# A change to a kernel

A Trainium2 kernel in raw Bass. Each change is traced through the code before it is run; then its result is given, and at the end why.

## The inputs

From the reference program:

~~~python
kernel_name = 'mk_hybrid_d1_jaxref_r8_27d63e'
~~~

The reference program's inputs, by name, type and shape:

~~~text
L0_attn_a_x: float32 [1, 2048, 128]
L0_attn_a_qkv_w: float32 [384, 128]
L0_attn_a_qkv_b: float32 [384]
L0_attn_a_proj_w: float32 [128, 128]
L0_attn_a_proj_b: float32 [128]
L0_attn_b_w_qkv: float32 [384, 128]
L0_attn_b_w_proj: float32 [128, 128]
L0_attn_b_b_proj: float32 [128]
L0_ffn_W_r: float32 [128, 128]
L0_ffn_W_k: float32 [128, 128]
L0_ffn_W_v: float32 [128, 128]
L0_ffn_mu_r: float32 [128]
L0_ffn_mu_k: float32 [128]
~~~

## The kernel

This version passes the check below. Parts that the changes do not touch are left out, as marked.

~~~python
from contextlib import ExitStack
import concourse.bass as bass
from concourse import mybir
ALU = mybir.AluOpType
ACT = mybir.ActivationFunctionType
AX = mybir.AxisListType
F32 = mybir.dt.float32
BF16 = mybir.dt.bfloat16
P = 128
N = 2048
C = 128
H = 16
D = C // H
NT = N // P
CHUNKS = 4
TPC = NT // CHUNKS
CW = N // CHUNKS
QUADS = 4
HQ = H // QUADS
QW = CW // 2
UT = TPC // 2
UNITS = CHUNKS * QUADS * 2
STEPS = NT // 2
TOTAL = UNITS * STEPS
LN_EPS = 1e-5
Z_EPS = 2.0 ** -23
SCALE = float(D) ** -0.5
SL = 64
S_MAX = 32
S_C = 40
SCORE_BANKS = 3
PROBS = 12
LEAD = STEPS + 3
LAG = 2
SUMS_STEP = 2
STORE_SUMS_STEP = LAG - 1
LATE_PE = {7: [("ht", 0)], 8: [("ht", 1)], 9: [("rk", 0)], 10: [("v", 0), ("ht", 2)], 11: [("rk", 1)], 12: [("v", 1)],
           13: [("ht3", 0), ("rk", 2)], 14: [("v", 2)]}
LATE_ACT = {7: [("ht", 0)], 8: [("ht", 1)], 9: [("gate", 0)], 10: [("ht", 2)], 11: [("gate", 1)],
            13: [("ht3", 0), ("gate", 2)]}
LATE_DVE = {5: [("stats", 4), ("apply", 4)], 6: [("stats", 5), ("apply", 5)],
# ... lines 42 to 44 left out
NORMS = [(0, i) for i in range(CHUNKS)] + [(which, i) for which in (1, 2) for i in range(CHUNKS - 1)]
NORMS += [(1, CHUNKS - 1), (2, CHUNKS - 1)] + [(3, i) for i in range(CHUNKS)]
ACT_NORMS = (0, 3)
EARLY_HEADS = H // 2
B_PAIR = 0
B_RING = 4
B_OUT = 7
B_XT = 2
def xt_bank(i):
    return B_OUT if i == CHUNKS - 1 else B_XT + i % 2
B_K, B_Q, B_V = 4, 5, 6
B_HT, B_R, B_KV, B_CTX = 0, 1, 2, 3
B_Q3, B_LAST_HT, B_LAST_KV, B_LAST_R = 4, 5, 6, B_OUT
def ht_bank(which, i):
    return B_LAST_HT if i == CHUNKS - 1 or (which, i) == (2, CHUNKS - 2) else B_HT
def q3_bank(i):
    return B_HT if i == 0 else B_Q3
W_COLS = {}
for _name, _n in (("qkv", 3 * C), ("qkv_b", 3 * C), ("proj", C), ("proj_b", C), ("lin_qkv", 3 * C), ("lin_proj", C),
                  ("lin_proj_b", C), ("r", C), ("k", C), ("v", C), ("mu", 2)):
    W_COLS[_name] = (sum(n for _, n in W_COLS.values()), _n)
W_TOTAL = sum(n for _, n in W_COLS.values())
W_FIRST = 6 * C
K_COS, K_SIN, K_IDENT, K_BLOCK, K_TOTAL = 0, 64, 128, 256, 384
def chunk_of(n):
    return n // (2 * QUADS)
def quad_of(n):
    return 2 * (n // QUADS % 2) + n % 2
def half_of(n):
    return n // 2 % 2
def first_tile(n):
    return TPC * chunk_of(n) + UT * half_of(n)
def beside(n, s):
    if s == SUMS_STEP and n > 0 and n % QUADS == 0:
        return [("sums", n // QUADS - 1)]
    if n % (2 * QUADS) == 1 and n > 1 and s in (0, 2):
        return [("att" if s == 0 else "proj", n // (2 * QUADS))]
    return []
LAST_ITEM = ("att", CHUNKS)
def ring_places():
    keys = []
    for n in range(UNITS):
        for s in range(STEPS):
            keys += [("scores", n, s, h) for h in range(HQ)] + beside(n, s)
    return keys + [LAST_ITEM]
def build(nc, x_in, w_in, k_in, out):
    ctx = ExitStack()
    with ctx:
        def sb(name, shape, dt):
            return ctx.enter_context(nc.sbuf_tensor(name, shape, dt))
        def sem(name):
            return ctx.enter_context(nc.semaphore(name))
        ps = ctx.enter_context(nc.psum_tensor("ps", [P, 8, 512], F32))
# ... lines 98 to 102 left out
        stats = sb("stats", [P, TPC, 6], F32)
# ... lines 104 to 120 left out
        kn_raw = sb("kn_raw", [P, NT * H * SL // 2], F32)
# ... lines 122 to 137 left out
        proj = first_raw[:, 4640:5152]
        def wcol(name, a=0, b=None):
            at, n = W_COLS[name]
            return w[:, at + a:at + (n if b is None else b)]
        ident = kc[:, K_IDENT:K_IDENT + P]
# ... lines 143 to 145 left out
        ht1 = qn_raw[:, 0:N + 1]
# ... lines 147 to 158 left out
        xk = late[:, o:o + 1024].rearrange("p (b n) -> p b n", b=2)
        at3 = kn_raw[:, 0:1024].rearrange("p (b t c) -> p b t c", b=2, t=TPC)
        att3 = kn_raw[:, 1024:2048].rearrange("p (b n) -> p b n", b=2)
        zz = kn_raw[:, 2048:2048 + 2 * TPC * H].rearrange("p (a t h) -> p a t h", a=2, t=TPC)
        ctxm = kn_raw[:, 2200:2200 + C + H]
        ksum = kn_raw[:, 2400:2401]
        x_in_s = [sem(f"x_loaded{i}") for i in range(CHUNKS)]
        w1_s, w2_s, k_s = sem("first_weights_loaded"), sem("other_weights_loaded"), sem("constants_loaded")
        identb_s = sem("identb_ready")
        pads_s = sem("pads_ready")
        filler_s = sem("filler_ready")
        stats_s = sem("ln_stats_ready")
        pool_chain = sem("pool_chain")
# ... lines 172 to 174 left out
        ht_s = sem("ht_ready")
# ... lines 176 to 187 left out
        xb_s = sem("x_with_proj_bias")
        queries_s = [sem(f"queries_turned{b}") for b in range(2)]
        stacks_s = [sem(f"queries_with_max_turned{b}") for b in range(2)]
        kdma_s = [[sem(f"keys_turned{g}_{i}") for i in range(CHUNKS)] for g in (2, 3)]
# ... lines 192 to 204 left out
        x1_s = sem("x1_ready")
        late_s = sem("late_constants_ready")
        mix_s = sem("mixed_ready")
        r_s, kk_s, v_s = sem("r_ready"), sem("k_ready"), sem("v_ready")
        sg_s, kr_s = sem("gate_ready"), sem("relu_ready")
        ks_s = sem("square_ready")
        xf_s = sem("ffn_added")
# ... lines 212 to 214 left out
        ctxm_s = sem("context_masked")
        lo_s = sem("lin_out_ready")
        ln_s = sem("lin_out_scaled")
        lt_s = sem("lin_out_turned")
        lta_s = sem("lin_out_stored")
        lp_s = sem("lin_proj_ready")
        lx_s = sem("lin_added")
        out_s = sem("out_written")
        block = ctx.enter_context(nc.Block())
        start_keys = [("keys", 1, i) for i in range(CHUNKS)]
        RING0 = len(start_keys)
        place = {key: i for i, key in enumerate(start_keys + ring_places())}
        def ring(key, plus=1):
            return place[key] + plus
        def turned_by(n, first):
            return 16 * UT * sum(m % 2 == n % 2 for m in range(first, n + 1))
        def bank(key):
            return B_RING + place[key] % SCORE_BANKS
        @block.sync
        def _(sp):
# ... lines 235 to 241 left out
            sp.dma_start(w[:, W_FIRST:], w_in[:, W_FIRST:]).then_inc(w2_s, 16)
            def turn_queries(dst, done, n):
                g = quad_of(n)
                for t in range(UT):
                    rows = qn_rows[:, first_tile(n) + t, SL * HQ * g:SL * HQ * (g + 1)]
                    sp.dma_start_transpose(dst[:, n % 2, :, t * P:(t + 1) * P], rows).then_inc(done[n % 2], 16)
            def turn_other_keys(g, i):
                sp.wait_ge(late_split, i + 1)
                for t in range(i * TPC, (i + 1) * TPC):
                    rows = kn_rows[:, t, SL * HQ * g:SL * HQ * (g + 1)]
                    sp.dma_start_transpose(kb[:, 2 * g:2 * g + 2, t * P:(t + 1) * P], rows).then_inc(kdma_s[g - 2][i], 16)
            def queries_split(n):
                return chunk_of(n) + 2 if n >= QUADS else 1
# ... lines 255 to 267 left out
            for i in range(CHUNKS):
                sp.wait_ge(xf_s, CHUNKS + i + 1)
                sp.dma_start(ov[:, i * TPC:(i + 1) * TPC, :], x[:, i * TPC:(i + 1) * TPC, :]).then_inc(out_s, 16)
            sp.wait_ge(out_s, 16 * CHUNKS)
        @block.gpsimd
        def _(pool):
            links = [0]
            def link(ins):
                links[0] += 1
                ins.then_inc(pool_chain, 1)
                pool.wait_ge(pool_chain, links[0])
            def pads(raw):
                words = raw[:, :].rearrange("p (g s) -> p g s", s=SL // 2)
                pool.memset(words[:, :, S_MAX // 2:S_C // 2], 0.0)
                return pool.memset(words[:, :, (S_C + 16) // 2:], 0.0)
# ... lines 283 to 329 left out
            def split(z, to_, heads, first_slots, second_slots, third_slot):
                hs = slice(heads[0], heads[1])
                z = z.rearrange("p t (h d) -> p t h d", h=H)[:, :, hs]
                for slots in (first_slots, second_slots):
                    for at in slots:
                        ins = pool.tensor_copy(to_[:, :, hs, at:at + D], z)
                    link(ins)
                    part = to_[:, :, hs, slots[0]:slots[0] + D]
                    if slots is first_slots:
                        link(pool.tensor_tensor(z, z, part, ALU.subtract))
                return pool.tensor_tensor(to_[:, :, hs, third_slot:third_slot + D], z, part, ALU.subtract)
            def stack_q(i, heads=(0, H)):
                pool.wait_ge(q_taken, i + 1)
                rotate(qraw[:, i], i, 0, heads)
                split(qraw[:, i], qn[:, i * TPC:(i + 1) * TPC], heads, (0, 8, S_C), (16, 24),
                      S_C + 8).then_inc(q_split, 1)
            def stack_early_k(i):
                pool.wait_ge(k_taken, i + 1)
                rotate(kraw[:, i], i, 1, (0, EARLY_HEADS))
                pool.wait_ge(split_s, i)
                split(kraw[:, i], kn[:, i * TPC:(i + 1) * TPC], (0, EARLY_HEADS), (0,), (8,), S_C).then_inc(split_s, 1)
            def stack_other_k(i):
                heads = (EARLY_HEADS, H)
                rotate(kraw[:, i], i, 1, heads, add_bias=i > 0)
                k = kn[:, i * TPC:(i + 1) * TPC]
                link(split(kraw[:, i], k, heads, (0, 16), (8, 24), S_C))
                pool.tensor_copy(k[:, :, EARLY_HEADS:, S_C + 8:S_C + 8 + D],
                                 k[:, :, EARLY_HEADS:, 0:D]).then_inc(late_split, 1)
# ... lines 358 to 361 left out
            def add_value_bias(i):
                pool.wait_ge(v_taken, i + 1)
                for g in range(QUADS):
                    at = 16 * (g % 2)
                    v = vt[:, i * TPC:(i + 1) * TPC, HQ * g:HQ * g + HQ, at:at + D]
                    bias = wcol("qkv_b", 2 * C + 32 * g, 2 * C + 32 * g + 32).rearrange("p (h d) -> p h d", h=HQ)
                    ins = pool.tensor_tensor(v, v, bias.unsqueeze(1).broadcast_to([P, TPC, HQ, D]), ALU.add)
                ins.then_inc(values_s, 1)
            def lower(n, j):
                part = mpart[:, n % 2, :, :, j]
                link(pool.tensor_tensor(excess[:, :, :], part, negm[:, :, :], ALU.add))
                link(pool.tensor_scalar(excess[:, :, :], excess[:, :, :], 0.0, None, ALU.max))
                link(pool.tensor_tensor(negm[:, :, :], negm[:, :, :], excess[:, :, :], ALU.subtract))
            def begin_max(n):
                pool.wait_ge(pair_used, 2 * (n * STEPS + UT * (CHUNKS - 1)))
                link(pool.tensor_scalar(negm[:, :, :], mpart[:, n % 2, :, :, 0], -1.0, None, ALU.mult))
                for j in range(1, CHUNKS - 1):
                    lower(n, j)
            def put_max(n):
                q = quad_of(n)
                begin_max(n)
                pool.wait_ge(pair_used, 2 * (n + 1) * STEPS)
                lower(n, CHUNKS - 1)
                tiles = slice(first_tile(n), first_tile(n) + UT)
                slot = qn[:, tiles, HQ * q:HQ * q + HQ, S_MAX]
                link(pool.tensor_copy(slot, negm[:, :, :]))
                pool.tensor_tensor(qn[:, tiles, HQ * q:HQ * q + HQ, S_MAX + 1], negm[:, :, :], slot,
                                   ALU.subtract).then_inc(max_s, 1)
# ... lines 390 to 408 left out
            pb = wcol("proj_b").unsqueeze(1).broadcast_to([P, NT, C])
            pool.tensor_tensor(x[:, :, :], x[:, :, :], pb, ALU.add).then_inc(xb_s, 1)
            def scale_sums(m):
                pool.wait_ge(ring_used, ring(("sums", m)))
                v = turned.rearrange("p (t h b s) -> p t h b s", t=TPC, h=HQ, b=2)
                minus = negone[:, :].unsqueeze(1).unsqueeze(1).broadcast_to([P, TPC, HQ, 2])
                link(pool.tensor_tensor(rsum[:, :, :, :], v[:, :, :, :, D], minus, ALU.pow))
                for b in range(2):
                    at = 32 * (2 * (m % 2) + b)
                    ins = pool.tensor_tensor(attn[:, :, at:at + 32].rearrange("p t (h d) -> p t h d", h=HQ),
                                             v[:, :, :, b, 0:D],
                                             rsum[:, :, :, b].unsqueeze(3).broadcast_to([P, TPC, HQ, D]), ALU.mult)
                ins.then_inc(attn_s, 1)
            def add_proj(i):
                pool.wait_ge(ring_used, ring(("proj", i + 1)))
                pool.wait_ge(xb_s, 1)
                tiles = x[:, i * TPC:(i + 1) * TPC, :]
                pool.tensor_tensor(tiles, tiles, proj.rearrange("p (t c) -> p t c", t=TPC), ALU.add).then_inc(x1_s, 1)
            for n in range(UNITS):
                if CHUNKS + 3 <= n + 1 < UNITS:
                    put_max(n + 1)
                if n % QUADS == 0 and n > 0:
                    scale_sums(n // QUADS - 1)
                if n % (2 * QUADS) == 1 and n > 1:
                    add_proj(n // (2 * QUADS) - 1)
            for q in range(CHUNKS, 3 * CHUNKS):
                root(q)
            pool.wait_ge(xn_s, 3 * CHUNKS)
            pb = wcol("lin_proj_b").unsqueeze(1).broadcast_to([P, NT, C])
            pool.tensor_tensor(x[:, :, :], x[:, :, :], pb, ALU.add).then_inc(xb_s, 1)
            for q in range(3 * CHUNKS, 4 * CHUNKS):
                root(q)
        @block.scalar
        def _(act):
            def store_ht(q, dst, bank=B_OUT):
                act.wait_ge(xt_s, q + 1)
                act.activation(dst, ps[:, bank, :], ACT.Copy).then_inc(ht_s, 1)
            def apply_norm(q):
                i = NORMS[q][1]
                act.wait_ge(rstd_s, q + 1)
                if q == 1:
                    act.wait_ge(xn_s, 1)
                if q >= 2:
                    act.wait_ge(xt_s, q - 1)
                for t in range(TPC):
                    ins = act.activation(xn[:, q % 2, t, :], x[:, i * TPC + t, :], ACT.Identity,
                                         bias=shift[:, q % CHUNKS, t:t + 1], scale=rstd[:, q % CHUNKS, t:t + 1])
                ins.then_inc(xn_s, 1)
            def store_k(i):
                act.wait_ge(k_mm, i + 1)
                act.activation(kraw[:, i], ps[:, B_K, :].rearrange("p (t c) -> p t c", t=TPC),
                               ACT.Copy).then_inc(k_taken, 1)
            def store_q(i):
                act.wait_ge(q_mm, i + 1)
                act.activation(qraw[:, i], ps[:, B_Q, :].rearrange("p (t c) -> p t c", t=TPC),
                               ACT.Copy).then_inc(q_taken, 1)
            def store_v(i):
                act.wait_ge(v_mm, i + 1)
                act.wait_ge(zeros_s, 2)
                to = vt[:, i * TPC:(i + 1) * TPC, :, :].rearrange("p t (a b h) s -> p (t a) b h s", a=2, b=2)
                of = ps[:, B_V, :].rearrange("p (t b h d) -> p t b h d", b=2, h=HQ, d=D)
                for b in range(2):
                    ins = act.activation(to[:, :, b, :, 16 * b:16 * b + D], of[:, :, b], ACT.Copy)
                ins.then_inc(v_taken, 1)
            def repeats(i):
                act.wait_ge(split_s, i + 1)
                t = slice(i * TPC, (i + 1) * TPC)
                k = kn[:, t, 0:EARLY_HEADS, :]
                for to, of in ((16, 0), (24, 8), (S_C + 8, 0)):
                    last = act.activation(k[:, :, :, to:to + D], k[:, :, :, of:of + D], ACT.Copy)
                last.then_inc(dups_s, 1)
            def keys_of(bank, g, i):
                src = ps[:, bank, :].bitcast(BF16).rearrange("p (a n) -> p a n", a=2)
                return act.activation(kb[:, 2 * g:2 * g + 2, i * CW:(i + 1) * CW], src, ACT.Copy)
            def first_keys(i):
                act.wait_ge(kt_s, i + 1)
                keys_of(B_OUT, 0, i).then_inc(kt_used, 1)
            def first_queries():
                act.wait_ge(q0t_s, 1)
                src = ps[:, B_PAIR, 0:QW].bitcast(BF16).rearrange("p (a n) -> p a n", a=2)
                act.activation(qa[:, 0, :, :], src, ACT.Copy).then_inc(q0_s, 1)
            def first_ht(i):
                store_ht(i, ht0[:, 1 + i * CW:1 + (i + 1) * CW], xt_bank(i))
# ... lines 492 to 514 left out
            def next_keys(i):
                key = start_keys[i]
                act.wait_ge(ring_s, ring(key))
                keys_of(bank(key), *key[1:]).then_inc(ring_used, 1)
# ... lines 519 to 538 left out
            def store_sums(m):
                act.wait_ge(pv_s, (QUADS * m + QUADS) * STEPS)
                if m == 0:
                    for done in kdma_s[0] + kdma_s[1]:
                        act.wait_ge(done, 16 * TPC)
                act.activation(ot[:, m % 2, :], ps[:, B_OUT, :], ACT.Copy).then_inc(ot_s, 1)
            def step(n, kt):
                g = n * STEPS + kt
# ... lines 547 to 563 left out
                            late_ht(1 if job == "ht" else 2, i)
            def late_ht(norm, i):
                dst = ht0 if norm == 2 else ht1
                if (norm, i) == (1, 0):
                    act.wait_ge(stacks_s[(UNITS - 1) % 2], turned_by(UNITS - 1, 0))
                store_ht(NORMS.index((norm, i)), dst[:, 1 + i * CW:1 + (i + 1) * CW],
                         B_OUT if norm == 3 else ht_bank(norm, i))
            def gate_r(i):
                act.wait_ge(r_s, i + 1)
                if i >= 2:
                    act.wait_ge(xf_s, i - 1)
                act.activation(sg[:, i % 2, :], ps[:, B_R if i < CHUNKS - 1 else B_LAST_R, :], ACT.Tanh,
                               scale=0.5).then_inc(sg_s, 1)
            def store_q3(i):
                act.wait_ge(q3_s, i + 1)
                act.activation(qt[:, i * CW:(i + 1) * CW], ps[:, q3_bank(i), :], ACT.Relu).then_inc(q3a_s, 1)
            def store_kv3(i):
                if i >= 2:
                    act.wait_ge(ctx_s, i - 1)
                act.wait_ge(kv3_s, 2 * i + 1)
                act.activation(kn3[:, i % 2, :, :], ps[:, B_R, :].rearrange("p (t c) -> p t c", t=TPC), ACT.Relu)
                act.wait_ge(kv3_s, 2 * i + 2)
                act.activation(vn3[:, i % 2, :, 0:C], ps[:, B_KV, :].rearrange("p (t c) -> p t c", t=TPC),
                               ACT.Copy).then_inc(kv3a_s, 1)
            for n in range(UNITS):
                for kt in range(STEPS):
# ... lines 590 to 604 left out
            store_q3(CHUNKS - 1)
            def square(i):
                q = CHUNKS + i
                act.wait_ge(kk_s, q + 1)
                if i >= 1:
                    act.wait_ge(ks_s, q)
                act.activation(kr, ps[:, 1 + 3 * (i % 2), :], ACT.Relu).then_inc(kr_s, 1)
                act.wait_ge(kr_s, i + 1)
                act.wait_ge(v_s, q - 1)
                act.activation(ks[:, i % 2, :], kr, ACT.Square).then_inc(ks_s, 1)
            def gate(i):
                q = CHUNKS + i
                act.wait_ge(r_s, q + 1)
                act.wait_ge(xf_s, q - 1)
                act.activation(sg[:, i % 2, :], ps[:, 3 * (i % 2), :], ACT.Tanh, scale=0.5).then_inc(sg_s, 1)
            def store_att3(i):
                act.wait_ge(lt_s, i + 1)
                act.activation(att3[:, i % 2, :], ps[:, 4 + i % 2, :], ACT.Copy).then_inc(lta_s, 1)
            def last_norm(i):
                apply_norm(NORMS.index((3, i)))
            store_att3(0)
            store_att3(1)
            store_att3(2)
            last_norm(0)
            late_ht(3, 0)
            store_att3(3)
            last_norm(1)
            late_ht(3, 1)
            last_norm(2)
            late_ht(3, 2)
            last_norm(3)
            square(0)
            late_ht(3, 3)
            gate(0)
            for i in range(1, CHUNKS):
                square(i)
                gate(i)
        @block.tensor
        def _(pe):
            def keep_busy(count, bank=B_OUT):
                for _ in range(count):
                    pe.matmul(ps[:, bank, :], filler[:, 0:P], filler[:, :], start=True, stop=True)
# ... lines 647 to 649 left out
            pe.wait_ge(identb_s, 1)
            def turn_xn(q, bank=B_OUT, free=None):
                pe.wait_ge(xn_s, q + 1)
                free = q if free is None else free
                if free > 0:
                    pe.wait_ge(ht_s, free)
                for t in range(TPC):
                    last = pe.transpose(ps[:, bank, t * P:(t + 1) * P], xn[:, q % 2, t, :], ident)
                last.then_inc(xt_s, 1)
            def qkv(i, part):
                if part == 0:
                    pe.wait_ge(ht_s, i + 1)
                    if i == 0:
                        pe.wait_ge(w1_s, 16)
# ... lines 664 to 671 left out
            def turn_keys(bank, g, i):
                dst = ps[:, bank, :].bitcast(BF16)
                for a in range(2):
                    for t in range(TPC):
                        src = kn_rows[:, i * TPC + t, 2 * SL * (2 * g + a):2 * SL * (2 * g + a + 1)]
                        at = a * CW + t * P
                        last = pe.transpose(dst[:, at:at + P], src, identb[:, :])
                return last
            def first_keys(i):
                pe.wait_ge(dups_s, i + 1)
                if i == 0:
                    pe.wait_ge(pads_s, 1)
                else:
                    pe.wait_ge(kt_used, i)
                turn_keys(B_OUT, 0, i).then_inc(kt_s, 1)
            def first_queries():
                pe.wait_ge(q_split, 1)
                dst = ps[:, B_PAIR, :].bitcast(BF16)
                for a in range(2):
                    for t in range(UT):
                        at = a * QW + t * P
                        last = pe.transpose(dst[:, at:at + P], qn_rows[:, t, 2 * SL * a:2 * SL * (a + 1)], identb[:, :])
                last.then_inc(q0t_s, 1)
            def first_turn(i):
                turn_xn(i, xt_bank(i), i - 1)
# ... lines 697 to 709 left out
            def ring_free(key):
                if ring(key, 1 - SCORE_BANKS) > 0:
                    pe.wait_ge(ring_used, ring(key, 1 - SCORE_BANKS))
            def max_scores(g, pr):
                n, s = divmod(g, STEPS)
                j, t = divmod(s, UT)
                if n in (QUADS, QUADS + 1) and t == 0 and pr == 0:
                    pe.wait_ge(kdma_s[n - QUADS][j], 16 * TPC)
                if g > 0:
                    pe.wait_ge(pair_used, 2 * g - 1 + pr)
                for odd in range(2):
                    rows = slice(SL * odd, SL * odd + SL)
                    last = pe.matmul(ps[:, B_PAIR + 2 * pr + odd, :], qa[rows, n % 2, pr, t * P:(t + 1) * P],
                                     kb[rows, 2 * quad_of(n) + pr, j * CW:(j + 1) * CW], start=True, stop=True)
                last.then_inc(pair_s, 1)
# ... lines 725 to 739 left out
            def turn_sums(m):
                key = ("sums", m)
                pe.wait_ge(ot_s, m + 1)
                ring_free(key)
                for t in range(TPC):
                    last = pe.transpose(ps[:, bank(key), t * P:(t + 1) * P], ot[:, m % 2, t * P:(t + 1) * P], ident)
                last.then_inc(ring_s, 1)
            def turn_attn(key):
                pe.wait_ge(attn_s, 2 * key[1])
                ring_free(key)
                for t in range(TPC):
                    last = pe.transpose(ps[:, bank(key), t * P:(t + 1) * P], attn[:, t, :], ident)
                last.then_inc(ring_s, 1)
            def project(key):
                pe.wait_ge(ring_used, ring(("att", key[1])))
                ring_free(key)
                for t in range(TPC):
                    last = pe.matmul(ps[:, bank(key), t * P:(t + 1) * P], attT[:, t * P:(t + 1) * P],
                                     wcol("proj"), start=True, stop=True)
                last.then_inc(ring_s, 1)
            def do_beside(key):
                what, n = key[:2]
                if what == "sums":
                    turn_sums(n)
                elif what == "att":
                    turn_attn(key)
                else:
                    project(key)
# ... lines 768 to 782 left out
            def step(n, kt):
# ... lines 784 to 800 left out
                if g >= TOTAL - NT:
                    for job in LATE_PE.get(g - TOTAL + NT, ()):
                        late_job(*job)
            def natural(bank, groups, width=P):
                for t in range(TPC):
                    for m, (z, at, wt) in enumerate(groups):
                        last = pe.matmul(ps[:, bank, t * width:(t + 1) * width], z[:, at + t * P:at + (t + 1) * P],
                                         wt, start=(m == 0), stop=(m == len(groups) - 1))
                return last
            def product_k(q, i, k_bank):
                pe.wait_ge(mix_s, 2 * q + 1)
                pe.matmul(ps[:, k_bank, :], wcol("k"), xk[:, i % 2, :], start=True, stop=True).then_inc(kk_s, 1)
            def product_r(q, i, r_bank):
                pe.wait_ge(mix_s, 2 * q + 2)
                natural(r_bank, ((xr[:, i % 2, :], 0, wcol("r")),)).then_inc(r_s, 1)
            def late_job(job, i):
                if job == "ht":
                    if i == 0:
                        pe.wait_ge(pair_used, 2 * UNITS * STEPS)
                    turn_xn(NORMS.index((1, i)), ht_bank(1, i))
                elif job == "rk":
                    if i >= 1:
                        pe.wait_ge(sg_s, i)
                        pe.wait_ge(xf_s, i)
                    if i == CHUNKS - 1:
                        pe.wait_ge(x1_s, CHUNKS)
                        product_k(i, i, B_LAST_KV)
                        product_r(i, i, B_LAST_R)
                    else:
                        product_k(i, i, B_KV)
                        product_r(i, i, B_R)
                elif job == "v":
                    pe.wait_ge(ks_s, i + 1)
                    natural(B_KV if i < CHUNKS - 1 else B_LAST_KV, ((ks[:, i % 2, :], 0, wcol("v")),)).then_inc(v_s, 1)
                elif job == "ht3":
                    if i == 1:
                        pe.wait_ge(q3a_s, 1)
                    q = NORMS.index((2, i))
                    turn_xn(q, ht_bank(2, i), q - 1 if i == CHUNKS - 2 else None)
                elif job in ("q3", "k3", "v3"):
                    pe.wait_ge(ht_s, NORMS.index((2, i)) + 1)
                    at = 1 + i * CW
                    if job == "q3":
                        if i >= 2:
                            pe.wait_ge(q3a_s, i)
                        pe.matmul(ps[:, q3_bank(i), :], wcol("lin_qkv", 0, C), ht0[:, at:at + CW], start=True,
                                  stop=True).then_inc(q3_s, 1)
                        return
                    if job == "k3":
                        if i >= 1:
                            pe.wait_ge(kv3a_s, i)
                        pe.wait_ge(sg_s, CHUNKS - 1)
                    else:
                        pe.wait_ge(xf_s, CHUNKS - 1)
                    m, to = (1, B_R) if job == "k3" else (2, B_KV)
                    natural(to, ((ht0, at, wcol("lin_qkv", m * C, (m + 1) * C)),)).then_inc(kv3_s, 1)
                else:
                    pe.wait_ge(kv3a_s, i + 1)
                    for t in range(TPC):
                        last = pe.matmul(ps[:, B_CTX, 0:C + 1], kn3[:, i % 2, t, :], vn3[:, i % 2, t, 0:C + 1],
                                         start=(i == 0 and t == 0), stop=(i == CHUNKS - 1 and t == TPC - 1))
                    last.then_inc(ctx_s, 1)
            items = iter(start_keys)
            def turn_next():
                key = next(items)
                ring_free(key)
                turn_keys(bank(key), *key[1:]).then_inc(ring_s, 1)
# ... lines 868 to 911 left out
            for g in range(UNITS * STEPS - LAG, UNITS * STEPS):
                for half in range(2):
                    sums(g, half)
            pe.wait_ge(ot_s, UNITS // QUADS)
            for t in range(TPC):
                last = pe.transpose(ps[:, B_OUT, t * P:(t + 1) * P], ot[:, (UNITS // QUADS - 1) % 2, t * P:(t + 1) * P], ident)
# ... lines 918 to 926 left out
            for job, i in (("v3", 0), ("ht3", 1), ("ht3", 2), ("ctx", 0), ("q3", 1), ("ht", 3), ("k3", 1), ("v3", 1),
                           ("rk", 3), ("v", 3), ("ctx", 1), ("q3", 2), ("k3", 2), ("v3", 2), ("ctx", 2), ("ht3", 3),
                           ("k3", 3), ("v3", 3), ("q3", 3), ("ctx", 3)):
                late_job(job, i)
            def ffn_k(i):
                q = CHUNKS + i
                if i >= 2:
                    pe.wait_ge(ks_s, q - 1)
                product_k(q, i, 3 * (i % 2) + 1)
            def ffn_r(i):
                q = CHUNKS + i
                if i >= 2:
                    pe.wait_ge(sg_s, q - 1)
                product_r(q, i, 3 * (i % 2))
            def ffn_v(i):
                q = CHUNKS + i
                pe.wait_ge(ks_s, q + 1)
                pe.wait_ge(xf_s, q - 1)
                natural(2 + 3 * (i % 2), ((ks[:, i % 2, :], 0, wcol("v")),)).then_inc(v_s, 1)
            pe.wait_ge(ctxm_s, 1)
            def lin_out(i):
                pe.wait_ge(q3a_s, i + 1)
                if i >= 2:
                    pe.wait_ge(ln_s, i - 1)
                for t in range(TPC):
                    last = pe.matmul(ps[:, 2 * (i % 2) + t // 2, (t % 2) * 256:(t % 2) * 256 + C + H],
                                     qt[:, i * CW + t * P:i * CW + (t + 1) * P], ctxm, start=True, stop=True)
                last.then_inc(lo_s, 1)
            def lin_turn(i):
                pe.wait_ge(ln_s, i + 1)
                if i == 0:
                    pe.wait_ge(q3a_s, CHUNKS)
                if i >= 2:
                    pe.wait_ge(lta_s, i - 1)
                for t in range(TPC):
                    last = pe.transpose(ps[:, 4 + i % 2, t * P:(t + 1) * P], at3[:, i % 2, t, :], ident)
                last.then_inc(lt_s, 1)
            def lin_proj(i):
                pe.wait_ge(lta_s, i + 1)
                if i >= 1:
                    pe.wait_ge(lx_s, i)
                natural(6, ((att3[:, i % 2, :], 0, wcol("lin_proj")),)).then_inc(lp_s, 1)
            def turn_last(i):
                turn_xn(NORMS.index((3, i)))
            lin_out(0)
            lin_out(1)
            lin_turn(0)
            lin_proj(0)
            for i in range(1, CHUNKS - 1):
                lin_turn(i)
                lin_out(i + 1)
                lin_proj(i)
            turn_last(0)
            lin_turn(CHUNKS - 1)
            lin_proj(CHUNKS - 1)
            turn_last(1)
            pe.wait_ge(ht_s, NORMS.index((3, 2)))
            keep_busy(5)
            turn_last(2)
            ffn_k(0)
            ffn_r(0)
            ffn_k(1)
            turn_last(3)
            ffn_r(1)
            ffn_v(0)
            ffn_k(2)
            ffn_v(1)
            ffn_r(2)
            ffn_k(3)
            ffn_r(3)
            ffn_v(2)
            ffn_v(3)
        @block.vector
        def _(dve):
            links = [0]
            def link(ins):
                links[0] += 1
                ins.then_inc(chain, 1)
                dve.wait_ge(chain, links[0])
            dve.memset(vt[:, 0:NT // 2, :, :], 0.0).then_inc(zeros_s, 1)
            dve.wait_ge(k_s, 16)
            dve.tensor_copy(identb[:, :], ident).then_inc(identb_s, 1)
            late_links = [0]
            def late_link(ins):
                late_links[0] += 1
                ins.then_inc(late_chain, 1)
                dve.wait_ge(late_chain, late_links[0])
            def ln_stats(q, i, link=link):
                if q >= 1:
                    dve.wait_ge(stats_s, q)
                if q >= CHUNKS:
                    dve.wait_ge(xn_s, q - CHUNKS + 1)
                    dve.wait_ge(x1_s, min(i + 1, CHUNKS))
                for t in range(TPC):
                    ins = dve.bn_stats(stats[:, t, :], x[:, i * TPC + t, :])
                link(ins)
                for t in range(TPC):
                    ins = dve.bn_aggr(mv[:, q % CHUNKS, t, :], stats[:, t, :])
                ins.then_inc(stats_s, 1)
            def ln_apply(q, i):
                dve.wait_ge(rstd_s, q + 1)
                dve.wait_ge(stats_s, q + 1)
                if q >= 2:
                    dve.wait_ge(xt_s, q - 1)
                for t in range(TPC):
                    ins = dve.tensor_scalar(xn[:, q % 2, t, :], x[:, i * TPC + t, :], mv[:, q % CHUNKS, t, 0:1],
                                            rstd[:, q % CHUNKS, t:t + 1], ALU.subtract, ALU.mult)
                ins.then_inc(xn_s, 1)
            def stack_first_k():
                dve.wait_ge(k_mm, 1)
                dve.wait_ge(w1_s, 16)
                bias = wcol("qkv_b", C, 2 * C).unsqueeze(1).broadcast_to([P, TPC, C])
                dve.tensor_tensor(kraw[:, 0], ps[:, B_K, :].rearrange("p (t c) -> p t c", t=TPC), bias,
                                  ALU.add).then_inc(k_taken, 1)
                dve.wait_ge(k_taken, 1)
                rotate(kraw[:, 0, :, 0:EARLY_HEADS * D])
                split(kn[:, 0:TPC], (0,), (8,), S_C).then_inc(split_s, 1)
            def stack_first_q():
                dve.wait_ge(q_taken, 1)
                dve.wait_ge(split_s, 1)
                dve.wait_ge(pads_s, 2)
                q = qraw[:, 0, :, 0:EARLY_HEADS * D]
                bias = wcol("qkv_b", 0, EARLY_HEADS * D).unsqueeze(1).broadcast_to([P, TPC, EARLY_HEADS * D])
                link(dve.tensor_tensor(q, q, bias, ALU.add))
                rotate(q)
                split(qn[:, 0:TPC], (0, 8, S_C), (16, 24), S_C + 8).then_inc(q_split, 1)
# ... lines 1053 to 1066 left out
            def split(to_, first_slots, second_slots, third_slot):
                to_ = to_[:, :, 0:EARLY_HEADS]
                z = krot.rearrange("p t (h d) -> p t h d", h=EARLY_HEADS)
                for slots in (first_slots, second_slots):
                    for at in slots:
                        ins = dve.tensor_copy(to_[:, :, :, at:at + D], z)
                    link(ins)
                    part = to_[:, :, :, slots[0]:slots[0] + D]
                    if slots is first_slots:
                        link(dve.tensor_tensor(z, z, part, ALU.subtract))
                return dve.tensor_tensor(to_[:, :, :, third_slot:third_slot + D], z, part, ALU.subtract)
            def take_x(i):
                dve.wait_ge(x_in_s[i], 16)
                ln_stats(i, i)
# ... lines 1081 to 1086 left out
            def take_max(g):
                n, s = divmod(g, STEPS)
                j, t = divmod(s, UT)
                if s == 0 and n >= 2:
                    dve.wait_ge(max_s, n - 1)
                for pr in range(2):
                    dve.wait_ge(pair_s, 2 * g + pr + 1)
                    dve.tensor_reduce(mpart[:, n % 2, t, 2 * pr:2 * pr + 2, j],
                                      ps[:, B_PAIR + 2 * pr:B_PAIR + 2 * pr + 2, :],
                                      AX.X, ALU.max).then_inc(pair_used, 1)
# ... lines 1097 to 1108 left out
            def add_last_proj():
                dve.wait_ge(last_s, 2)
                dve.wait_ge(xb_s, 1)
                tiles = x[:, (CHUNKS - 1) * TPC:CHUNKS * TPC, :]
                dve.tensor_tensor(tiles, tiles, ps[:, B_OUT, :].rearrange("p (t c) -> p t c", t=TPC),
                                  ALU.add).then_inc(x1_s, 1)
            def step(n, kt):
                g = n * STEPS + kt
                if g + LEAD < TOTAL:
                    take_max(g + LEAD)
                if g >= TOTAL - NT:
                    for job, i in LATE_DVE.get(g - TOTAL + NT, ()):
                        late_job(job, i)
            def late_constants():
                dve.wait_ge(q_split, CHUNKS + 1)
                dve.wait_ge(stacks_s[(UNITS - 1) % 2], turned_by(UNITS - 1, 0))
                dve.memset(ht1[:, 0:1], 0.0)
                dve.memset(vn3[:, :, :, C:C + 1], 1.0).then_inc(late_s, 1)
                dve.wait_ge(late_s, 1)
            def mix(q, i):
                dve.wait_ge(ht_s, NORMS.index((1 if q < CHUNKS else 3, i)) + 1)
                if q >= 1:
                    dve.wait_ge(mix_s, 2 * q)
                if q >= 2:
                    dve.wait_ge(r_s, q - 1)
                h, before_ = ht1[:, 1 + i * CW:1 + (i + 1) * CW], ht1[:, i * CW:(i + 1) * CW]
                late_link(dve.tensor_tensor(diff, h, before_, ALU.subtract))
                dve.scalar_tensor_tensor(xk[:, i % 2, :], diff, wcol("mu", 1, 2), before_, ALU.mult,
                                         ALU.add).then_inc(mix_s, 1)
                dve.scalar_tensor_tensor(xr[:, i % 2, :], diff, wcol("mu", 0, 1), before_, ALU.mult,
                                         ALU.add).then_inc(mix_s, 1)
            def gate_add(q, i, bank):
                t = slice(i * TPC, (i + 1) * TPC)
                dve.wait_ge(sg_s, q + 1)
                dve.wait_ge(v_s, q + 1)
                late_link(dve.scalar_tensor_tensor(vs, sg[:, i % 2, :], 1.0, ps[:, bank, :], ALU.add, ALU.mult))
                dve.scalar_tensor_tensor(x[:, t, :], vs.rearrange("p (t c) -> p t c", t=TPC), 0.5, x[:, t, :],
                                         ALU.mult, ALU.add).then_inc(xf_s, 1)
                dve.wait_ge(xf_s, q + 1)
            def late_job(job, i):
                if job == "constants":
                    late_constants()
                elif job == "stats":
                    ln_stats(i, NORMS[i][1], late_link)
                elif job == "apply":
                    ln_apply(i, NORMS[i][1])
                elif job == "mix":
                    mix(i, i)
                elif job == "square":
                    dve.wait_ge(kk_s, i + 1)
                    if i >= 2:
                        dve.wait_ge(v_s, i - 1)
                    z = ps[:, B_KV if i < CHUNKS - 1 else B_LAST_KV, :]
                    late_link(dve.tensor_scalar(kr, z, 0.0, None, ALU.max))
                    dve.tensor_tensor(ks[:, i % 2, :], kr, kr, ALU.mult).then_inc(ks_s, 1)
                elif job == "add":
                    gate_add(i, i, B_KV if i < CHUNKS - 1 else B_LAST_KV)
# ... lines 1166 to 1184 left out
            heads = block_mask.rearrange("p (h d) -> p h d", h=H)[:, :, 0]
            dve.tensor_scalar(ctxm[:, C:C + H], heads, ksum, None, ALU.mult).then_inc(ctxm_s, 1)
            def lin_scale(i):
                dve.wait_ge(lo_s, i + 1)
                if i >= 2:
                    dve.wait_ge(lt_s, i - 1)
                if i >= 1:
                    dve.wait_ge(ln_s, i)
                v = ps[:, 2 * (i % 2):2 * (i % 2) + 2, :].rearrange("p b (t c) -> p (b t) c", t=2)
                late_link(dve.tensor_scalar(zz[:, 0], v[:, :, C:C + H], Z_EPS, None, ALU.add))
                late_link(dve.reciprocal(zz[:, 1], zz[:, 0]))
                dve.tensor_tensor(at3[:, i % 2].rearrange("p t (h d) -> p t h d", h=H),
                                  v[:, :, 0:C].rearrange("p t (h d) -> p t h d", h=H),
                                  zz[:, 1].unsqueeze(3).broadcast_to([P, TPC, H, D]), ALU.mult).then_inc(ln_s, 1)
            def lin_add(i):
                t = slice(i * TPC, (i + 1) * TPC)
                dve.wait_ge(lp_s, i + 1)
                if i == 0:
                    dve.wait_ge(xb_s, 2)
                dve.tensor_tensor(x[:, t, :], x[:, t, :], ps[:, 6, :].rearrange("p (t c) -> p t c", t=TPC),
                                  ALU.add).then_inc(lx_s, 1)
                dve.wait_ge(lx_s, i + 1)
                ln_stats(3 * CHUNKS + i, i, late_link)
            lin_scale(0)
            lin_scale(1)
            lin_add(0)
            lin_scale(2)
            lin_add(1)
            lin_scale(3)
            lin_add(2)
            lin_add(3)
            for i in range(CHUNKS):
                mix(CHUNKS + i, i)
            for i in range(CHUNKS):
                gate_add(CHUNKS + i, i, 2 + 3 * (i % 2))
def rope_tables():
    import numpy as np
    inv = (np.float32(1.0) / np.float32(10000.0) ** (np.arange(0, D, 2, dtype=np.float32) / np.float32(D))).astype(np.float32)
    freqs = (np.arange(N, dtype=np.float32)[:, None] * inv[None, :]).astype(np.float32)
    def lay(z):
        return z.astype(np.float32).reshape(NT, P, D // 2).transpose(1, 0, 2).reshape(P, NT * D // 2)
    return lay(np.cos(freqs.astype(np.float64))), lay(np.sin(freqs.astype(np.float64)))
def kernel(**inputs):
# ... lines 1228 to 1231 left out
    def rows(v):
        return np.broadcast_to(v[None, :], (P, v.shape[0]))
# ... lines 1234 to 1247 left out
    args = [nc.dram_tensor(n, a.shape, mybir.dt.from_np(a.dtype), kind="ExternalInput").ap() for n, a in arrays.items()]
    out = nc.dram_tensor("out_dram", (N, C), F32, kind="ExternalOutput").ap()
# ... lines 1250 to 1253 left out
~~~

## The check

Each version is built for the chip and then run in the instruction-level simulator with its race detector on. The run must end, and the outputs must be finite and agree with the reference within bounds. A version can fail by a data race, a semaphore race, a deadlock, NaN or inf, wrong values, a read of memory that it has not written, or a refusal by the build. The simulator fills memory that was never written with NaN and refuses most reads of bytes that still belong to an earlier tile.

## Change 1, to the kernel above

~~~diff
--- before.py
+++ after.py
@@ -50,6 +50,7 @@
 B_RING = 4
 B_OUT = 7
 B_XT = 2
+B_SUM = 6
 def xt_bank(i):
     return B_OUT if i == CHUNKS - 1 else B_XT + i % 2
 B_K, B_Q, B_V = 4, 5, 6
@@ -66,6 +67,8 @@
 W_TOTAL = sum(n for _, n in W_COLS.values())
 W_FIRST = 6 * C
 K_COS, K_SIN, K_IDENT, K_BLOCK, K_TOTAL = 0, 64, 128, 256, 384
+def mixed(q):
+    return 2 * (q if q <= CHUNKS else q - 1)
 def chunk_of(n):
     return n // (2 * QUADS)
 def quad_of(n):
@@ -162,6 +165,9 @@
         zz = kn_raw[:, 2048:2048 + 2 * TPC * H].rearrange("p (a t h) -> p a t h", a=2, t=TPC)
         ctxm = kn_raw[:, 2200:2200 + C + H]
         ksum = kn_raw[:, 2400:2401]
+        one_mu = kn_raw[:, 2404:2406]
+        w_now = kn_raw[:, 2560:2816].rearrange("p (m c) -> p m c", m=2)
+        w_prev = kn_raw[:, 2816:3072].rearrange("p (m c) -> p m c", m=2)
         x_in_s = [sem(f"x_loaded{i}") for i in range(CHUNKS)]
         w1_s, w2_s, k_s = sem("first_weights_loaded"), sem("other_weights_loaded"), sem("constants_loaded")
         identb_s = sem("identb_ready")
@@ -218,7 +224,9 @@
         lt_s = sem("lin_out_turned")
         lta_s = sem("lin_out_stored")
         lp_s = sem("lin_proj_ready")
-        lx_s = sem("lin_added")
+        lx_s = sem("lin_added_stored")
+        ls_s = sem("lin_added_stats")
+        fold_s = sem("scaled_weights_ready")
         out_s = sem("out_written")
         block = ctx.enter_context(nc.Block())
         start_keys = [("keys", 1, i) for i in range(CHUNKS)]
@@ -424,9 +432,18 @@
                 pool.wait_ge(xb_s, 1)
                 tiles = x[:, i * TPC:(i + 1) * TPC, :]
                 pool.tensor_tensor(tiles, tiles, proj.rearrange("p (t c) -> p t c", t=TPC), ALU.add).then_inc(x1_s, 1)
+            def scale_weights():
+                for done in kdma_s[0] + kdma_s[1]:
+                    pool.wait_ge(done, 16 * TPC)
+                link(pool.tensor_scalar(one_mu, wcol("mu"), -1.0, 1.0, ALU.mult, ALU.add))
+                for m, name in enumerate(("r", "k")):
+                    pool.tensor_scalar(w_now[:, m, :], wcol(name), wcol("mu", m, m + 1), None, ALU.mult)
+                    pool.tensor_scalar(w_prev[:, m, :], wcol(name), one_mu[:, m:m + 1], None, ALU.mult).then_inc(fold_s, 1)
             for n in range(UNITS):
                 if CHUNKS + 3 <= n + 1 < UNITS:
                     put_max(n + 1)
+                if n == UNITS // 2 + 1:
+                    scale_weights()
                 if n % QUADS == 0 and n > 0:
                     scale_sums(n // QUADS - 1)
                 if n % (2 * QUADS) == 1 and n > 1:
@@ -620,22 +637,32 @@
             def store_att3(i):
                 act.wait_ge(lt_s, i + 1)
                 act.activation(att3[:, i % 2, :], ps[:, 4 + i % 2, :], ACT.Copy).then_inc(lta_s, 1)
+            def store_sum(i):
+                t = slice(i * TPC, (i + 1) * TPC)
+                act.wait_ge(lp_s, i + 1)
+                act.activation(x[:, t, :], ps[:, B_SUM, :].rearrange("p (t c) -> p t c", t=TPC),
+                               ACT.Copy).then_inc(lx_s, 1)
             def last_norm(i):
+                act.wait_ge(lx_s, i + 1)
                 apply_norm(NORMS.index((3, i)))
             store_att3(0)
+            store_sum(0)
             store_att3(1)
+            store_sum(1)
             store_att3(2)
             last_norm(0)
+            store_sum(2)
+            store_att3(3)
             late_ht(3, 0)
-            store_att3(3)
             last_norm(1)
+            store_sum(3)
             late_ht(3, 1)
             last_norm(2)
+            square(0)
             late_ht(3, 2)
+            gate(0)
             last_norm(3)
-            square(0)
             late_ht(3, 3)
-            gate(0)
             for i in range(1, CHUNKS):
                 square(i)
                 gate(i)
@@ -808,10 +835,10 @@
                                          wt, start=(m == 0), stop=(m == len(groups) - 1))
                 return last
             def product_k(q, i, k_bank):
-                pe.wait_ge(mix_s, 2 * q + 1)
+                pe.wait_ge(mix_s, mixed(q) + 1)
                 pe.matmul(ps[:, k_bank, :], wcol("k"), xk[:, i % 2, :], start=True, stop=True).then_inc(kk_s, 1)
             def product_r(q, i, r_bank):
-                pe.wait_ge(mix_s, 2 * q + 2)
+                pe.wait_ge(mix_s, mixed(q) + 2)
                 natural(r_bank, ((xr[:, i % 2, :], 0, wcol("r")),)).then_inc(r_s, 1)
             def late_job(job, i):
                 if job == "ht":
@@ -942,7 +969,17 @@
                 q = CHUNKS + i
                 pe.wait_ge(ks_s, q + 1)
                 pe.wait_ge(xf_s, q - 1)
+                if i == 0:
+                    pe.wait_ge(ln_s, CHUNKS)
                 natural(2 + 3 * (i % 2), ((ks[:, i % 2, :], 0, wcol("v")),)).then_inc(v_s, 1)
+            def folded_k():
+                pe.wait_ge(ht_s, NORMS.index((3, 0)) + 1)
+                pe.wait_ge(fold_s, 2)
+                pe.wait_ge(ln_s, 3)
+                pe.matmul(ps[:, 1, :], w_now[:, 1, :], ht1[:, 1:1 + CW], start=True, stop=False)
+                pe.matmul(ps[:, 1, :], w_prev[:, 1, :], ht1[:, 0:CW], start=False, stop=True).then_inc(kk_s, 1)
+            def folded_r():
+                natural(0, ((ht1, 1, w_now[:, 0, :]), (ht1, 0, w_prev[:, 0, :]))).then_inc(r_s, 1)
             pe.wait_ge(ctxm_s, 1)
             def lin_out(i):
                 pe.wait_ge(q3a_s, i + 1)
@@ -961,37 +998,48 @@
                 for t in range(TPC):
                     last = pe.transpose(ps[:, 4 + i % 2, t * P:(t + 1) * P], at3[:, i % 2, t, :], ident)
                 last.then_inc(lt_s, 1)
+            def lin_rest(i, t):
+                if t == 0 and i == 0:
+                    pe.wait_ge(xb_s, 2)
+                    pe.wait_ge(xf_s, CHUNKS)
+                if t == 0 and i >= 1:
+                    pe.wait_ge(lx_s, i)
+                    pe.wait_ge(ls_s, i)
+                pe.matmul(ps[:, B_SUM, t * C:(t + 1) * C], ident, x[:, i * TPC + t, :], start=True, stop=False)
             def lin_proj(i):
-                pe.wait_ge(lta_s, i + 1)
-                if i >= 1:
-                    pe.wait_ge(lx_s, i)
-                natural(6, ((att3[:, i % 2, :], 0, wcol("lin_proj")),)).then_inc(lp_s, 1)
+                for t in range(TPC):
+                    lin_rest(i, t)
+                    if t == 0:
+                        pe.wait_ge(lta_s, i + 1)
+                    last = pe.matmul(ps[:, B_SUM, t * C:(t + 1) * C], att3[:, i % 2, t * P:(t + 1) * P],
+                                     wcol("lin_proj"), start=False, stop=True)
+                last.then_inc(lp_s, 1)
             def turn_last(i):
                 turn_xn(NORMS.index((3, i)))
             lin_out(0)
             lin_out(1)
             lin_turn(0)
             lin_proj(0)
-            for i in range(1, CHUNKS - 1):
-                lin_turn(i)
-                lin_out(i + 1)
-                lin_proj(i)
+            lin_turn(1)
+            lin_out(2)
+            lin_proj(1)
+            lin_turn(2)
+            lin_out(3)
+            lin_proj(2)
             turn_last(0)
-            lin_turn(CHUNKS - 1)
-            lin_proj(CHUNKS - 1)
+            lin_turn(3)
+            lin_proj(3)
+            folded_k()
             turn_last(1)
-            pe.wait_ge(ht_s, NORMS.index((3, 2)))
-            keep_busy(5)
+            folded_r()
             turn_last(2)
-            ffn_k(0)
-            ffn_r(0)
             ffn_k(1)
+            ffn_v(0)
+            ffn_r(1)
             turn_last(3)
-            ffn_r(1)
-            ffn_v(0)
             ffn_k(2)
+            ffn_r(2)
             ffn_v(1)
-            ffn_r(2)
             ffn_k(3)
             ffn_r(3)
             ffn_v(2)
@@ -1011,15 +1059,19 @@
                 late_links[0] += 1
                 ins.then_inc(late_chain, 1)
                 dve.wait_ge(late_chain, late_links[0])
-            def ln_stats(q, i, link=link):
+            def ln_stats(q, i, link=link, of=None):
                 if q >= 1:
                     dve.wait_ge(stats_s, q)
                 if q >= CHUNKS:
                     dve.wait_ge(xn_s, q - CHUNKS + 1)
                     dve.wait_ge(x1_s, min(i + 1, CHUNKS))
                 for t in range(TPC):
-                    ins = dve.bn_stats(stats[:, t, :], x[:, i * TPC + t, :])
-                link(ins)
+                    ins = dve.bn_stats(stats[:, t, :], x[:, i * TPC + t, :] if of is None else of[:, t, :])
+                if of is not None:
+                    ins.then_inc(ls_s, 1)
+                    dve.wait_ge(ls_s, i + 1)
+                else:
+                    link(ins)
                 for t in range(TPC):
                     ins = dve.bn_aggr(mv[:, q % CHUNKS, t, :], stats[:, t, :])
                 ins.then_inc(stats_s, 1)
@@ -1128,7 +1180,7 @@
             def mix(q, i):
                 dve.wait_ge(ht_s, NORMS.index((1 if q < CHUNKS else 3, i)) + 1)
                 if q >= 1:
-                    dve.wait_ge(mix_s, 2 * q)
+                    dve.wait_ge(mix_s, mixed(q))
                 if q >= 2:
                     dve.wait_ge(r_s, q - 1)
                 h, before_ = ht1[:, 1 + i * CW:1 + (i + 1) * CW], ht1[:, i * CW:(i + 1) * CW]
@@ -1196,26 +1248,23 @@
                 dve.tensor_tensor(at3[:, i % 2].rearrange("p t (h d) -> p t h d", h=H),
                                   v[:, :, 0:C].rearrange("p t (h d) -> p t h d", h=H),
                                   zz[:, 1].unsqueeze(3).broadcast_to([P, TPC, H, D]), ALU.mult).then_inc(ln_s, 1)
-            def lin_add(i):
-                t = slice(i * TPC, (i + 1) * TPC)
+            def lin_stats(i):
                 dve.wait_ge(lp_s, i + 1)
-                if i == 0:
-                    dve.wait_ge(xb_s, 2)
-                dve.tensor_tensor(x[:, t, :], x[:, t, :], ps[:, 6, :].rearrange("p (t c) -> p t c", t=TPC),
-                                  ALU.add).then_inc(lx_s, 1)
-                dve.wait_ge(lx_s, i + 1)
-                ln_stats(3 * CHUNKS + i, i, late_link)
+                ln_stats(3 * CHUNKS + i, i, of=ps[:, B_SUM, :].rearrange("p (t c) -> p t c", t=TPC))
             lin_scale(0)
             lin_scale(1)
-            lin_add(0)
+            lin_stats(0)
             lin_scale(2)
-            lin_add(1)
+            lin_stats(1)
             lin_scale(3)
-            lin_add(2)
-            lin_add(3)
-            for i in range(CHUNKS):
-                mix(CHUNKS + i, i)
-            for i in range(CHUNKS):
+            lin_stats(2)
+            lin_stats(3)
+            dve.wait_ge(lx_s, CHUNKS)
+            mix(CHUNKS + 1, 1)
+            mix(CHUNKS + 2, 2)
+            gate_add(CHUNKS, 0, 2)
+            mix(CHUNKS + 3, 3)
+            for i in range(1, CHUNKS):
                 gate_add(CHUNKS + i, i, 2 + 3 * (i % 2))
 def rope_tables():
     import numpy as np
~~~

### Trace

1. Hunks in order.
- `B_SUM = 6` names PSUM bank 6; `mixed(q)` renumbers `mix_s`.
- `one_mu`, `w_now`, `w_prev` are new views of `kn_raw`, words 2404:2406, 2560:2816 and 2816:3072.
- `lx_s` is renamed; `ls_s` and `fold_s` are new.
- Pool gains `scale_weights`, called at n = 17.
- ACT gains `store_sum` (bank 6 to `x`), a wait in `last_norm`, and a new tail order.
- PE: `product_k`/`product_r` wait on `mixed`; `ffn_v(0)` waits `ln_s`; `folded_k`, `folded_r` and `lin_rest` are new; `lin_proj` accumulates onto `x`; `keep_busy` and its wait go; the tail is reordered.
- DVE: `ln_stats` may read PSUM; `lin_stats` replaces `lin_add`; `mix(4, 0)` goes; `gate_add(4)` moves before `mix(7)`.

2. The new words in `kn_raw`. A tile of `kn` is 16*64/2 = 512 words, so words 2404 to 3071 are tiles 4 and 5, and the whole is 8192 words. The printed neighbours end before them: `zz` is 2048 to 2175, `ctxm` 2200 to 2343, `ksum` 2400. Are the keys still to be read? Groups 2 and 3 are read by the DMA transposes, and `scale_weights` waits each `kdma_s` for `16 * TPC`. Groups 0 and 1 are read by PE transposes at the start. At n = 17 Pool has run `put_max(18)`, which waits `pair_used` at 2*19*8 = 304, through DVE and `pair_s` behind those transposes. Other views of `kn_raw` in lines 143 to 158 are left out (`ot` may be one), so overlap with those cannot be settled.

3. Operands of `scale_weights`. `W_FIRST` is 768, so `r`, `k` and `mu` come in the second load. Pool already reads `wcol("proj_b")` from that load before its loop; its wait is in left-out lines. `one_mu` is linked before `w_prev` reads it. The last `w_prev` increments `fold_s` to 2. Each Q7 core takes the instructions in turn over its own partitions, and the Trainium skill's GPSIMD page says an instruction completes when all eight cores are done, so `fold_s` 2 also covers both `w_now`. No PSUM operand is used, and each scalar of `w_now` and `w_prev` is a [P, 1] column.

4. Arithmetic of the fold. `mix` gives diff*mu + before = h*mu + before*(1 - mu). `w_now` is W scaled per input channel by mu, `w_prev` by 1 - mu; index 0 is `r` and 1 is `k`, as in `mix`. `folded_k` multiplies by `ht1[:, 1:1 + CW]` and `ht1[:, 0:CW]`; `folded_r` uses starts 1 and 0. Column 0 is zeroed in `late_constants`. The columns read, 0 to 512, are rewritten by `late_ht(3, 0)`, and `folded_k` waits `ht_s` 13. `late_ht(3, 1)` begins at column 513, so there is no clash with `folded_r`.

5. Accumulation flags. `lin_rest(i, t)` has `start=True`, and the projection of the same 128 columns follows with `start=False` before the next t starts. A start clears bits of the whole bank, but the slices before it are finished and keep their data. Each pair of `folded_r` is also closed before the next. `folded_k` is one pair over 512 columns. Sums are whole.

6. Is bank 6 free at `lin_rest(0, 0)`? Its last user is `B_LAST_KV`, read by `gate_add(3)`, and the PE waits `xf_s` 4. The bias on `x` needs `xb_s` 2, also waited. For i = 1 it waits `lx_s` 1 and `ls_s` 1, so both readers are done; i = 3 waits 3 and 3. `x` is written by `store_sum(i)` only after `lp_s` i + 1, so the PE read is complete and the Pool and DVE writes lie behind it.

7. Two readers of bank 6: `store_sum(i)` on ACT and `lin_stats(i)` on DVE both wait only `lp_s` i + 1. Does anything order them? Nothing does. The Trainium skill's PSUM page says that ScalarE and VectorE reads of one bank and quadrant at once raise a collision on the chip, reads against reads included. The data themselves are not in conflict, since neither writes the bank. Whether the simulator's detector counts two reads is not shown. This remains the main risk.

8. Stats. For q = 12 `ln_stats` waits `stats_s` 12, `xn_s` 9, `x1_s` 1. The last `bn_stats` raises `ls_s`, and `bn_aggr` waits it at i + 1: same ordering as `late_link` gave. The DVE may read PSUM, with one PSUM input. `last_norm(i)` waits `lx_s` i + 1 before reading `x`, and `apply_norm` waits `rstd_s`; the body of `root` is left out.

9. Deadlock, first half. PE: turn 0, proj 0, turn 1 (`ln_s` 2), out 2 (`ln_s` 1), proj 1 (`lta_s` 2, `lx_s` 1, `ls_s` 1), turn 2 (`ln_s` 3), out 3, proj 2 (`lta_s` 3, `lx_s` 2, `ls_s` 2). ACT gives att3 0, sum 0, att3 1, sum 1, att3 2 in step. DVE runs scale 2 after `lp_s` 1 and scale 3 after `lp_s` 2; `lo_s` 3 and 4 come before the PE needs `ln_s` 3 and 4. `turn_last(0)` needs `xn_s` 13, and ACT's `last_norm(0)` needs `lx_s` 1 and `rstd_s` 13. Then turn 3 lets ACT pass `store_att3(3)`, after sum 2 on `lp_s` 3. Proj 3 needs `lta_s` 4, `lx_s` 3, `ls_s` 3, all earlier. No cycle.

10. Second half. `folded_k` needs `ht_s` 13, ACT's `late_ht(3, 0)` after `xt_s` 13. `turn_last(1)` needs `xn_s` 14, before sum 3. `square(0)` needs `kk_s` 5 from `folded_k`; `late_ht(3, 2)` needs `xt_s` 15, which follows `folded_r`; `gate(0)` needs `r_s` 5. `ffn_k(1)` needs `mix_s` mixed(5)+1 = 9: the early mixes made 8, and `mix(5, 1)` makes 9 and 10. Its wait `ht_s` 14 is met by `late_ht(3, 1)`. `mix(6)` waits `mix_s` 10, `r_s` 5. `gate_add(4)` waits `sg_s` 5 and `v_s` 5; `ffn_v(0)` stands before `turn_last(3)`, so `mix(7)` on `ht_s` 16 is not blocked by it. `ffn_k(3)` waits 13, `ffn_r(3)` 14: met by `mix(7)`.

11. Bank reuse in the tail. Banks 0 and 1: `folded_k` waits `ln_s` 3, and scale 2 was the last reader. Banks 2 and 3: `ffn_v(0)` waits `ln_s` 4, and `ffn_r(1)` follows on the PE, whose matmuls run in order. Banks 4 and 5: att3 stores are covered by `lta_s` 4 in proj 3. `ffn_k(2)` into bank 1 waits `ks_s` 5; `ffn_r(2)` into bank 0 waits `sg_s` 5; `ffn_v(2)` into bank 2 waits `xf_s` 5. `ks[:, 0]` is rewritten by `square(2)` after `v_s` 5. DVE waits `lx_s` 4 before `gate_add` reads `x`. All close.

12. Weighing. No printed line shows a deadlock, stale read, or wrong product. The riskiest new access is the shared read of bank 6 in step 7: its reuse is closed by the waits on both `lx_s` and `ls_s` in `lin_rest`, but the two reads are unordered with each other. If that is counted, B is the failure; second comes a hidden alias of `kn_raw`. The forecast is a pass, with that reserve.

Verdict before the run: it passes the check (chance of passing: 66 in 100).

### Result

The version failed with a data race.

~~~text
PsumBankConflict: PSUM bank conflict (core 0): DVE READ(ps) and the earlier Activation READ(ps) both use PSUM bank 6, partitions 0-31, and nothing orders them: the earlier instruction is Activation instruction #1125 and engine DVE is only synchronized with Activation instructions through #1124.
Prior Instruction I-4078 : ACT Activation wait:S[lin_proj_ready]>=1 out=[dt.float32@x_set:[[2048, 128], [1, 512]]] in=[dt.float32@ps_set+3072:[[4096, 128], [1, 512]], 0, 1, 0] func=ActivationFunctionType.Copy  update:S[lin_added_stored]++1
Current Instruction I-13249 : DVE BNStats wait:S[x1_ready]>=1 out=[dt.float32@stats_set:[[24, 128], [1, 6]]] in=[dt.float32@ps_set+3072:[[4096, 128], [1, 128]]] 
~~~

## Trying a fix

Step 7 found this: Activation #1125, `store_sum(0)` behind `lin_proj_ready` >= 1, and the DVE `bn_stats` both read bank 6. The DVE is synchronized only through #1124. `lin_stats` must also wait `lx_s` at i + 1, which `store_sum(i)` raises in the same rounds.

~~~diff
--- before.py
+++ after.py
@@ -1251,4 +1251,5 @@
             def lin_stats(i):
                 dve.wait_ge(lp_s, i + 1)
+                dve.wait_ge(lx_s, i + 1)
                 ln_stats(3 * CHUNKS + i, i, of=ps[:, B_SUM, :].rearrange("p (t c) -> p t c", t=TPC))
             lin_scale(0)
~~~

Each DVE read of bank 6 now follows the ACT copy, and `lin_rest` already holds the next write behind both. The new wait could close a cycle. For i = 2, ACT first needs `rstd_s` 13, from `lin_stats(0)`; for i = 3 it needs `ln_s` 4, scaled before `lin_stats(2)`, and `rstd_s` 14, from `lin_stats(1)`. None waits on itself. Hidden views of `kn_raw` and later faults remain the reserve. Chance of passing: 87 in 100.

The patched version passed the check.

The run confirms that one order between the two readers was enough, and that the waits close no cycle; the patched version was not run on a chip. It cures the fault and keeps the change. It gives up the overlap of the copy with the statistics, which could not safely share the bank. `wait_ge(lp_s, i + 1)` in `lin_stats` and `wait_ge(lx_s, CHUNKS)` now add no order, nor does the `lx_s` wait in `lin_rest`.

## Why change 1 failed

The deciding rule is in the Trainium skill's PSUM page: ScalarE and VectorE accesses to one bank and quadrant must not overlap, reads against reads included. A counted release by the PE orders each reader after the matmuls, but not the readers with each other. Before the change `lin_add` on the DVE alone read the bank, and its statistics read `x` in SBUF. On a chip an overlap ends in error 1004 and mostly wrong data, and the common release makes one likely (not run).

The trace in hindsight. Step 7 found the exact pair and wrote "Nothing does" about their order, then discounted it with "The data themselves are not in conflict, since neither writes the bank" and "Whether the simulator's detector counts two reads is not shown."

The first remark gives no safety, by the page that step 7 itself cites: colliding readers mostly get wrong data although neither writes. The second was a fair doubt, since the check names no bank conflict; the run answers it, and the check counts the unordered reads as a data race. The printed code and the PSUM page already showed the hazard on the chip, so step 12's pass with a "reserve" did not follow from its own finding.

The second doubt, a hidden alias of the new `kn_raw` views, was not what the message reported. The patched version leaves `w_now`, `w_prev` and `one_mu` unchanged, and it passed in the simulator.

Step 4 has a slip that decides nothing: `late_ht(3, 0)` rewrites columns 1 to 512 of `ht1`, not 0 to 512. Column 0 keeps the zero of `late_constants`, which the fold needs for the first row.

To carry over. When a change lets ScalarE and VectorE both access one PSUM bank and quadrant, for instance after the same PE increment, look for an order between the two accesses; the PSUM page counts two overlapping reads of one bank and quadrant as a collision.
